# A change to a kernel

A Trainium2 kernel in raw Bass for eight cores. Each change is traced through the code before it is run; then its result is given, and at the end why.

## The inputs

From the reference program:

~~~python
kernel_name = 'mk_decoder_postln_d2_seqx_r8_70b428'
~~~

The reference program's inputs, by name, type and shape, before any split over the cores:

~~~text
x: float32 [8, 256, 128]
ctx_1024: float32 [8, 512, 128]
L0_attn_Wq: float32 [128, 128]
L0_attn_bq: float32 [128]
L0_attn_Wk: float32 [128, 128]
L0_attn_bk: float32 [128]
L0_attn_Wv: float32 [128, 128]
L0_attn_bv: float32 [128]
L0_attn_Wo: float32 [128, 128]
L0_attn_norm_w: float32 [8]
L0_xattn_Wq: float32 [128, 128]
L0_xattn_bq: float32 [128]
L0_xattn_Wk: float32 [128, 128]
L0_xattn_bk: float32 [128]
L0_xattn_Wv: float32 [128, 128]
L0_xattn_bv: float32 [128]
L0_xattn_Wo: float32 [128, 128]
L0_xattn_bo: float32 [128]
L0_ffn_w1: float32 [512, 128]
L0_ffn_conv_w: float32 [512, 1, 3]
L0_ffn_conv_b: float32 [512]
L0_ffn_w2: float32 [128, 512]
L1_attn_wq: float32 [128, 128]
L1_attn_wk: float32 [128, 128]
L1_attn_wv: float32 [128, 128]
L1_attn_wgq: float32 [128, 64]
L1_attn_wgk: float32 [128, 64]
L1_attn_wgv: float32 [128, 64]
L1_attn_r_out_w: float32 [64, 128]
L1_attn_gate_local_w: float32 [16, 8]
L1_attn_gate_remote_w: float32 [16, 8]
L1_attn_w_out: float32 [128, 128]
L1_xattn_ln_g: float32 [128]
L1_xattn_ln_b: float32 [128]
L1_xattn_cln_g: float32 [128]
L1_xattn_cln_b: float32 [128]
L1_xattn_Wq: float32 [128, 1024]
L1_xattn_Wkv: float32 [128, 128]
L1_xattn_Wo: float32 [1024, 128]
L1_xattn_Wff1: float32 [128, 1024]
L1_xattn_Wff2: float32 [512, 128]
L1_ffn_up: float32 [8, 256, 128]
L1_ffn_gate: float32 [8, 256, 128]
L1_ffn_down: float32 [8, 128, 256]
L1_ffn_router: float32 [8, 128]
L1_ffn_w_up_s: float32 [256, 128]
L1_ffn_w_gate_s: float32 [256, 128]
L1_ffn_w_down_s: float32 [128, 256]
~~~

## The kernel

This version passes the check below. Parts that the changes do not touch are left out, as marked.

~~~python
from contextlib import ExitStack
import numpy as np
import concourse.bass as bass
from concourse import mybir
F32 = mybir.dt.float32
F16 = mybir.dt.float16
BF16 = mybir.dt.bfloat16
ALU = mybir.AluOpType
ACT = mybir.ActivationFunctionType
AX = mybir.AxisListType
NCORES, S, D, SC = 8, 256, 128, 512
P = 128
NT = S // P
NK = SC // P
# ... lines 15 to 18 left out
HID = 512
# ... lines 20 to 22 left out
XH, XD = 16, 64
# ... lines 24 to 48 left out
SINGLE_PS = {name: n + 1 for n, name in enumerate(("kc", "rmsT", "v1", "wsum", "cnT", "xk", "xv", "g", "rt", "us"))}
CAUSAL_COUNT, causal_made = {}, [0, 0]
for t_ in range(2):
    for i_ in range(UNITS[t_]):
        if on_diagonal(t_, i_):
            causal_made[on_pool(t_, i_)] += 1
            CAUSAL_COUNT[t_, i_] = causal_made[on_pool(t_, i_)]
# ... lines 56 to 62 stand in the diff
AT_01 = (2, 2, 5, 5, 6, 6, 7, 1, 1, 2, 3, 4, 8, 8, 10)
AT_10 = (0, 1, 2, 3, 4, 4, 5, 5)
AT_11 = (0, 3, 2, 8, 0, 1, 3, 3, 9)
AT_20 = (0, 1, 1, 2, 4, 5)
# ... lines 67 to 71 left out
def tile(t):
    return slice(t * P, t * P + P)
# ... lines 74 to 79 left out
W_LOADS = (
# ... lines 81 to 83 left out
    [("xk", 128), ("xv", 64), ("xq", XH * XD), ("xo", XH * XD), ("ff1", 2 * HID), ("ff2", HID)],
# ... lines 85 to 88 left out
R_LOADS = ([("b0", 384), ("nw", DH), ("nws", DH)], [("bv1", 128), ("bo1", 128), ("cb", HID), ("gates", 256)])
# ... lines 90 to 94 left out
def decoder_program(nc, x, ctx, w, w12, rows, convrows, cst, out):
    with ExitStack() as st:
        def sb(name, shape, dt=F32):
            return st.enter_context(nc.sbuf_tensor(name, shape, dt))
# ... lines 99 to 102 left out
        sig = Signals()
# ... lines 104 to 129 left out
        wcl = sb("wcl", [P, 4])
        ident = sb("ident", [P, P])
        ident16 = sb("ident16", [P, P], F16)
        identb = sb("identb", [P, P], BF16)
        ones = sb("ones", [P, P])
# ... lines 135 to 141 left out
        def weight(name):
            a, b = W_AT[name]
            return W[:, a:b]
        def row(name):
            a, b = R_AT[name]
            return R[:, a:b]
# ... lines 148 to 156 left out
        X = sb("X", [P, NT, D])
        Y = sb("Y", [P, NT, D])
        XN = sb("XN", [P, NT, D])
        XT = sb("XT", [P, S])
        ZT = sb("ZT", [P, S])
        XNT = sb("XNT", [P, S])
        CTXT = sb("CTXT", [P, S])
        CNT = sb("CNT", [P, SC])
# ... lines 165 to 191 left out
        HT = sb("HT", [P, NT, HID], BF16)
# ... lines 193 to 203 left out
        KHL = sb("KHL", [P, SC], F16)
        KHX = sb("KHX", [P, SC], F16)
# ... lines 206 to 227 left out
        PS = st.enter_context(nc.psum_tensor("PS", [P, 8, 512], F32))
        def bank(k, lo=0, n=512):
            return PS[:, k, lo:lo + n]
        def sm(a, n):
            return SM[:, a:a + n]
        STATS, MV, VAR, VAR2, RSTD, RSTD2 = 0, 36, 48, 54, 486, 492
        SSUM, RMS2, QMAX = 64, 128, 416
        AMAX, INV, SCALE, DESCALE = 192, 194, 196, 198
# ... lines 236 to 252 left out
        def _(sp):
# ... lines 254 to 270 left out
            for t in range(NT):
                sp.wait_ge(sig["out"], t + 1)
                sp.dma_start(out[:, t, :], X[:, t, :]).then_inc(sig["stored"], 16)
            sp.wait_ge(sig["stored"], 16 * NT)
        @block.tensor
        def _(pe):
# ... lines 277 to 279 left out
            def single(name):
                done_once[0] += 1
                assert SINGLE_PS[name] == done_once[0]
                return sig["single_ps"], 1
# ... lines 284 to 290 left out
            def transpose_tile(src, t, name, ready, n):
                pe.wait_ge(sig[ready], n)
                tr(bank(t, 0, P), src[:, t, :], ident[:]).then_inc(sig[name], 1)
# ... lines 294 to 299 left out
            def keep_warm(place, k=None):
                n = scored[0]
                if FILL.get(place) and k is None and n >= 2:
                    pe.wait_ge(sig["p"], n - 1)
                for _ in range(FILL.get(place, 0)):
                    mm(bank(4 + n % 2 if k is None else k, 0, P), identb[:], identb[:], start=True, stop=True)
# ... lines 306 to 352 left out
            def weigh(L, t, i):
# ... lines 354 to 366 left out
                for j in range(HG):
                    a = g * HG * ROWS + j * ROWS
                    ins = mm(PS[j * ROWS:(j + 1) * ROWS, 6 + t, 0:nq], VP[L][:, kt, a:a + ROWS], PN[:, n % RING, j * nq:(j + 1) * nq],
                             start=i == 0, stop=i == UNITS[t] - 1, skip_group_check=True)
                if L:
                    for j in range(HG):
                        ins = mm(PS[j * ROWS:(j + 1) * ROWS, 6 + t, P:P + nq], ONE8[:, g * ROWS:(g + 1) * ROWS],
                                 PN[:, n % RING, j * nq:(j + 1) * nq], start=False, stop=i == UNITS[t] - 1, skip_group_check=True)
                ins.then_inc(sig["pv_ps"], 1)
            def square_scales():
                pe.wait_ge(sig["rms"], 1)
                pe.wait_ge(sig["qkT"], 2)
                for t in range(NT):
                    ins = tr(bank(0, t * P, P), RMSQ[:, t, :], ident[:])
                ins.then_inc(*single("rmsT"))
# ... lines 382 to 388 left out
            def attention(L, t, side=(), at=()):
                for i in range(UNITS[t] + LAG[2 * L + t]):
                    keep_warm((L, t, i))
# ... lines 392 to 394 left out
                        scores(L, t, i)
                    if i >= LAG[2 * L + t]:
                        weigh(L, t, i - LAG[2 * L + t])
                    for step in [s for s, a in zip(side, at) if a == i]:
# ... lines 399 to 409 stand in the diff
                pe.wait_ge(sig["xT"], 2 + t + 1)
                mm(bank(t, P, P), weight("q1"), XT[:, tile(t)], start=True, stop=True).then_inc(sig["qc_ps"], 1)
            def query_stack(t):
                pe.wait_ge(sig["qc"], t + 1)
# ... lines 414 to 417 left out
            def to_second(t):
                return [nothing, lambda: out_project(0, t), lambda: x_transpose(t, "x1", 0),
                        lambda: queries1(t), lambda: query_stack(t)]
            def to_ffn(t):
# ... lines 422 to 428 stand in the diff
                ins = mm(bank(2 + t), XST[:, t * P + k:t * P + k + P], WC[:, k, :], start=False, stop=k == 2)
                if k == 2:
                    ins.then_inc(sig["h_ps"], 1)
            pe.wait_ge(sig["pool_set"], 1)
            keep_warm("start")
            pe.wait_ge(sig["ident"], 1)
# ... lines 435 to 437 left out
            for t in range(NT):
                keep_warm(("qkv", t))
                pe.wait_ge(sig["xT"], t + 1)
                mm(bank(2 + t, 0, 384), XT[:, tile(t)], weight("qkv0"), start=True, stop=True).then_inc(sig["qkv_ps"], 1)
            transpose_tiles(CTX, 6, "cT_ps", "ctx_in", (16, 16))
            def stacks(t):
                keep_warm(("stacks", t))
                pe.wait_ge(sig["ident"], 2)
# ... lines 446 to 450 left out
            def keys1():
# ... lines 452 to 454 left out
                mm(bank(2, 0, S), weight("k1"), CTXT[:], start=True, stop=True).then_inc(*single("kc"))
# ... lines 456 to 460 left out
            def values1():
                pe.wait_ge(sig["qkT"], 4)
                for t in range(NT):
                    ins = mm(bank(1, t * P, P), CTXT[:, tile(t)], weight("v1"), start=True, stop=True)
                ins.then_inc(*single("v1"))
            def weight_sums():
                pe.wait_ge(sig["wabs"], 1)
                pe.wait_ge(sig["v1"], 1)
                mm(bank(1, 0, 2), ones[:], wsum[:], start=True, stop=True).then_inc(*single("wsum"))
# ... lines 470 to 479 left out
            keep_warm(("ffn", 1))
            turn()
            hidden_tap(0, 2)
            for k in range(3):
                hidden_tap(1, k)
            pe.wait_ge(sig["cn"], 1)
# ... lines 486 to 509 stand in the diff
                mm(bank(t, P, P), weight("q2"), XT[:, tile(t)], start=True, stop=True)
                mm(bank(t, 2 * P, P), weight("k2"), XT[:, tile(t)], start=True, stop=True).then_inc(sig["qc_ps"], 1)
            def stacks2(t):
# ... lines 513 to 518 stand in the diff
                pe.wait_ge(sig["q"], 2 + t + 1)
                mm(bank(t, 0, P), XT[:, tile(t)], weight("v2"), start=True, stop=True)
                for a in range(2):
                    ins = mm(bank(t, P + a * P, P), WGT[:, a, :], XT[:, tile(t)], start=True, stop=True)
                ins.then_inc(sig["v2_ps"], 1)
            def latent_stacks():
# ... lines 525 to 527 left out
                mm(PS[0:64, 1, 0:S], weight("gq"), XT[:], start=True, stop=True)
                mm(PS[0:64, 1, S:S + NL], weight("gk"), XP[:, 0:NL], start=True, stop=True)
                mm(PS[:, 1, S + NL:S + 2 * NL], XP[:], weight("gv"), start=True, stop=True).then_inc(*single("g"))
# ... lines 531 to 539 left out
            def latent_transpose(t):
                pe.wait_ge(sig["lp"], t + 1)
                for c in range(4):
                    ins = tr(bank(LATENT_BANK[t], c * P, P), LP[:, t, c * P:c * P + P], ident[:])
# ... lines 544 to 549 left out
            def latent_back(t):
                pe.wait_ge(sig["rem"], t + 1)
                tr(PS[0:64, LATENT_BANK[t], 0:P], REM[:, t, :], ident[:]).then_inc(sig["remT_ps"], 1)
            def latent_out():
                pe.wait_ge(sig["remT"], NT)
                mm(bank(LATENT_BANK[1], 0, S), weight("rout")[0:64, :], REMT[:], start=True, stop=True).then_inc(sig["rem2_ps"], 1)
            def latents():
                return [lambda f=f: [f(t) for t in range(NT)] for f in (latent_scores, latent_transpose, latent_weigh, latent_back)] + [latent_out]
            def to_wide(t):
                return [nothing, lambda: out_project(2, t),
                        lambda: transpose_tile(XN, t, "xnT_ps", "xn", t + 1)]
            for n, step in enumerate([lambda: x_transpose(0, "x3", 2), lambda: queries_keys2(0), lambda: x_transpose(1, "x3", 2),
                                      lambda: stacks2(0), lambda: values2(0)] + lead(2, 0)):
                keep_warm(("window", n))
                step()
            attention(2, 0, [lambda: queries_keys2(1), lambda: stacks2(1), lambda: values2(1), latent_stacks] + lead(2, 1), AT_20)
            attention(2, 1, latents() + [nothing] + to_wide(0), AT_21)
            def first_wide_q(t):
                pe.wait_ge(sig["xnT"], t + 1)
                mm(bank(FIRST_Q_BANK[t], t * P, P), weight("xq")[:, 0:P], XNT[:, tile(t)], start=True, stop=True).then_inc(sig["xq0_ps"], 1)
            def wide_q(c):
                if c > 1:
                    pe.wait_ge(sig["ql"], 1 if c == 2 else c)
                mm(bank(q_bank(c), 0, S), weight("xq")[:, c * P:c * P + P], XNT[:], start=True, stop=True).then_inc(sig["xq_ps"], 1)
            def wide_max(c, m):
# ... lines 575 to 583 left out
                mm(bank(1 + n % 2 if n else 3), QHI[:, c, m * P:m * P + P], KHL[:], start=True, stop=True).then_inc(sig["xmx_ps"], 1)
            def wide_max_pair(c, m):
# ... lines 586 to 588 left out
                for k, keys in enumerate((KHL, KHX)):
                    rows_ = slice(XD * k, XD * k + XD)
                    mm(bank(1 + (n + k) % 2), QHI[rows_, c, (m + k) * P:(m + k) * P + P], keys[rows_, :], start=True, stop=True).then_inc(
                        sig["xmx_ps"], 1)
            def wide_row(c):
                pe.wait_ge(sig["xmax"], 4 * c + 4)
                for m in range(4):
                    ins = mm(PS[0:1, 6, m * P:m * P + P], NMW[:, c, m:m + 1], ident16[:], start=True, stop=True)
                ins.then_inc(sig["row_ps"], 1)
            def wide_scores(c, kt):
                n = NK * c + kt
                if kt == 0:
                    pe.wait_ge(sig["row"], c + 1)
# ... lines 602 to 605 left out
                mm(o, KHL[:, kt * P:kt * P + P], QHI[:, c, :], start=True, stop=False)
                mm(o, KHX[:, kt * P:kt * P + P], QX[:, c, :], start=False, stop=True).then_inc(sig["sx_ps"], 1)
            def wide_weigh(c):
                pe.wait_ge(sig["px"], NK * c + NK)
# ... lines 610 to 630 left out
            def wide_ff(i):
# ... lines 632 to 639 left out
                mm(bank(o, S, S), weight("ff1")[:, HID + i * P:HID + i * P + P], XNT[:], start=True, stop=True).then_inc(sig["ff_ps"], 1)
# ... lines 641 to 693 left out
            pe.wait_ge(sig["px"], NP * NK)
# ... lines 695 to 700 left out
            ins.then_inc(*single("rt"))
            for c in range(4):
                ins = mm(bank(2 + c // 2, (c % 2) * S, S), weight("ugs")[:, c * P:c * P + P], XT[:], start=True, stop=True)
            ins.then_inc(*single("us"))
# ... lines 705 to 726 left out
            for c in range(2):
                for t in range(NT):
                    for e in range(NE):
                        pe.wait_ge(sig["hme"], c * NE // 2 + e // 2 + 1)
                        ins = mm(bank(2 + t, 0, P), HME[:, c, e, tile(t)], weight("down")[:, (c * NE + e) * D:(c * NE + e + 1) * D],
# ... lines 732 to 735 left out
        def _(act):
# ... lines 737 to 740 left out
            def copy_xT(n, t=None):
                act.wait_ge(sig["xT_ps"], n)
                if t is None:
                    f(XT[:], bank(0, 0, S), ACT.Copy).then_inc(*did("xT"))
                else:
                    f(XT[:, tile(t)], bank(t, 0, P), ACT.Copy).then_inc(*did("xT"))
# ... lines 747 to 762 left out
            def copy_queries(k, n, t):
                act.wait_ge(sig["q_ps"], n)
                f(QT[:, :, tile(t)], bank(k).rearrange("p (g n) -> p g n", g=NG), ACT.Copy).then_inc(*did("q"))
# ... lines 766 to 768 left out
            def copy_xsT(t):
                act.wait_ge(sig["xsT_ps"], t + 1)
                f(XST[:, 1 + t * P:1 + t * P + P], bank(t, 0, P), ACT.Copy).then_inc(*did("xsT"))
# ... lines 772 to 777 left out
            def high_queries(t):
                act.wait_ge(sig["roped" if t == 0 else "roped_pool"], 1)
                for n, (e, parts) in enumerate(((KE, slice(0, 2)), (QE, slice(0, 3, 2)))):
                    f(e[:, t].rearrange("p h (a e) -> p h a e", e=DH)[:, :, parts, :],
                      QR[:, t, (1 - n) * D:(2 - n) * D].rearrange("p (h e) -> p h e", e=DH).unsqueeze(2).to_broadcast([P, NH, 2, DH]),
                      ACT.Copy).then_inc(*did("qkhi"))
# ... lines 784 to 786 left out
            def stacks(t):
                act.wait_ge(sig["qkT_ps"], t + 1)
                for n, dst in ((1, K0), (0, Q0)):
                    f(dst[:, :, tile(t)], bank(t).bitcast(F16)[:, n * 512:n * 512 + 512].rearrange("p (g n) -> p g n", g=NG),
                      ACT.Copy).then_inc(*did("qkT"))
# ... lines 792 to 797 left out
            def square_scales():
                act.wait_ge(sig["single_ps"], SINGLE_PS["rmsT"])
                f(RMST[:], bank(0, 0, S), ACT.Copy).then_inc(*did("rmsT"))
            high_queries(0)
            act.wait_ge(sig["cT_ps"], 1)
            f(CTXT[:], bank(6, 0, S), ACT.Copy).then_inc(*did("cT"))
# ... lines 804 to 814 left out
                f(TH[:, t], bank(2 + t), ACT.Tanh, scale=0.5).then_inc(*did("th"))
            act.wait_ge(sig["hscale"], 1)
            f(U[:, 0, :], U[:, 0, :], ACT.Identity, scale=sm(SCALE, 1), bias=RNDS[:, 0:1]).then_inc(*did("rounded"))
            act.wait_ge(sig["rounded"], 1)
# ... lines 819 to 830 stand in the diff
            def gates2(t):
                act.wait_ge(sig["v2"], t + 1)
                f(GATE[:, :, tile(t)], bank(t, P, 2 * P).rearrange("p (a n) -> p a n", a=2), ACT.Tanh, scale=0.5).then_inc(*did("gate"))
            def latent_exp(t):
                act.wait_ge(sig["ls"], t + 1)
                f(LP[:, t], LP[:, t], ACT.Exp, scale=float(DH) ** -0.5).then_inc(*did("lp"))
            def latent_copy(t):
                act.wait_ge(sig["lpT_ps"], t + 1)
                f(LPT[:, t], bank(LATENT_BANK[t]), ACT.Copy).then_inc(*did("lpT"))
            def latent_back(t):
                act.wait_ge(sig["remT_ps"], t + 1)
                f(REMT[:, tile(t)], PS[0:64, LATENT_BANK[t], 0:P], ACT.Copy).then_inc(*did("remT"))
# ... lines 843 to 848 left out
            def to_wide(t):
                return [nothing, nothing, lambda: normed(t)]
            def latent_queries():
                act.wait_ge(sig["latkv"], 1)
                f(GQT[:], PS[0:64, 1, 0:S], ACT.Copy).then_inc(*did("gqT"))
# ... lines 854 to 859 left out
            attention(2, 1, latents() + [nothing] + to_wide(0), AT_21)
            def high_half(c, h, k, part, name):
                for to in range(2):
                    f(QHI[to * XD:(to + 1) * XD, c, h * S + part.start:h * S + part.stop], PS[h * XD:(h + 1) * XD, k, part], ACT.Copy).then_inc(
# ... lines 864 to 869 left out
            for step in to_wide(1):
# ... lines 871 to 876 left out
            def wide_row(c):
                act.wait_ge(sig["row_ps"], c + 1)
                f(QX[0:1, c, :], PS[0:1, 6, :], ACT.Copy).then_inc(*did("row"))
            def wide_exp(c, kt):
                act.wait_ge(sig["sx_ps"], NK * c + kt + 1)
# ... lines 882 to 884 left out
                f(PX[:, c % 2, kt, :], bank(3 + (NK * c + kt) % 2), ACT.Exp, scale=float(XD) ** -0.5, bias=LN_LIFT[:]).then_inc(*did("px"))
# ... lines 886 to 890 left out
            for c in range(NP):
                for kt in range(NK):
# ... lines 893 to 909 left out
        def _(pool):
            g_ = nc.gpsimd
            did = Steps("pool_step")
            def settle():
                pool.wait_ge(*did.latest())
            for m in (ident, identb, ident16):
# ... lines 916 to 918 left out
            for m, name in ((ident, "ident"), (identb, "pool_set"), (ident16, "ident")):
# ... lines 920 to 926 left out
            g_.memset(ones[:], 1.0).then_inc(*did("pool_set"))
            g_.memset(VP[0][:], 0.0).then_inc(*did("vp_set"))
            def inverse_root(width, b=0, again=False):
                pool.wait_ge(sig["var"], did.count.get("rstd", 0) + 1)
                if again:
                    g_.tensor_tensor(sm(RSTD2 + b, width), sm(VAR2 + b, width), powm[:, 0:width], ALU.pow).then_inc(*did("rstd2"))
                g_.tensor_tensor(sm(RSTD + b, width), sm(VAR + b, width), powm[:, 0:width], ALU.pow).then_inc(*did("rstd"))
# ... lines 934 to 970 left out
            g_.memset(KHX[0:64, :], 0.0).then_inc(*did())
# ... lines 972 to 976 left out
            g_.memset(KHX[0:1, :], 1.0).then_inc(*did("wide_set"))
# ... lines 978 to 984 left out
            def rotated():
# ... lines 986 to 994 left out
                g_.tensor_tensor(QR[:, 1], QR[:, 1], ROT[:, 1], ALU.add).then_inc(*did("roped_pool"))
# ... lines 996 to 998 left out
                g_.tensor_tensor(KE[:, 1, :, 16:24], kk, KE[:, 1, :, 0:8], ALU.subtract).then_inc(*did())
                pool.wait_ge(sig["qkhi"], 4)
                g_.tensor_tensor(QE[:, 1, :, 8:16], qq, QE[:, 1, :, 0:8], ALU.subtract).then_inc(*did("qe_pool"))
# ... lines 1002 to 1006 left out
            def ternary(n):
                pool.wait_ge(sig["wcl"], 1)
                t = TERN[:, n, :]
                g_.tensor_scalar(t, RAW12[:, n * HID:(n + 1) * HID], wcl[:, 2 + n:3 + n], ROUND, ALU.mult, ALU.add).then_inc(*did())
                settle()
                g_.tensor_scalar(t, t, -ROUND, 1.0, ALU.add, ALU.min).then_inc(*did())
                settle()
                if n == 0:
                    g_.tensor_scalar(t, t, -1.0, wcl[:, 0:1], ALU.max, ALU.mult).then_inc(*did("tern"))
# ... lines 1016 to 1023 left out
            inverse_root(NK, CTX_BLOCK)
# ... lines 1025 to 1031 left out
            def wide_sums(c):
                if c >= 2:
                    pool.wait_ge(sig["den_ps"], c - 1)
                pool.wait_ge(sig["px"], NK * c + 2)
                g_.tensor_tensor(XS[:, c % 2], PX[:, c % 2, 0], PX[:, c % 2, 1], ALU.add).then_inc(*did())
                for kt in range(2, NK):
                    settle()
                    pool.wait_ge(sig["px"], NK * c + kt + 1)
                    g_.tensor_tensor(XS[:, c % 2], XS[:, c % 2], PX[:, c % 2, kt], ALU.add).then_inc(*did("xadd" if kt == NK - 1 else None))
                settle()
                g_.tensor_tensor(halves(XS[:, c % 2], 1), XS[:, c % 2], halves(XS[:, c % 2], 0), ALU.subtract).then_inc(*did("xsum"))
# ... lines 1043 to 1048 left out
        def _(dve):
            v = nc.vector
            did = Steps("dve_step")
            def settle():
                dve.wait_ge(*did.latest())
            def norm_stats(src, tiles, block=0, again=False):
                for t in tiles:
                    v.bn_stats(sm(STATS + 6 * (block + t), 6), src[:, t, :]).then_inc(*did())
                settle()
                v.memset(sm(PAD, 1), 0.0)
                for t in tiles:
                    v.bn_aggr(sm(MV + 2 * (block + t), 2), sm(STATS + 6 * (block + t), 6)).then_inc(*did())
                settle()
                b, n = block + tiles[0], len(tiles)
                var = sm(MV + 2 * b, 2 * n).rearrange("p (t a) -> p t a", a=2)[:, :, 1]
                if again:
                    v.tensor_scalar(sm(VAR2 + b, n), var, 1.0 + EPS, EPS * EPS, ALU.mult, ALU.add).then_inc(*did())
                v.tensor_scalar(sm(VAR + b, n), var, EPS, None, ALU.add).then_inc(*did("var"))
                return did.count["var"]
            def norm_apply(dst, src, tiles, n, name, root=None):
                dve.wait_ge(sig["rstd" if root is None else "rstd2"], n)
                for t in tiles:
                    v.tensor_scalar(dst[:, t, :], src[:, t, :], sm(MV + 2 * t, 1), sm((RSTD if root is None else root) + t, 1), ALU.subtract, ALU.mult).then_inc(*did(name))
                settle()
            norms = {}
            def residual(L, t):
                dve.wait_ge(sig["o_ps"], 2 * L + t + 1)
                ps = bank(t, P, P)
                if L == 0:
                    v.scalar_tensor_tensor(out=Y[:, t, :], in0=XIN[:, t, :], scalar=2.0, in1=ps, op0=ALU.mult, op1=ALU.add).then_inc(*did())
# ... lines 1079 to 1088 stand in the diff
                    v.tensor_scalar(K4[L % 2][:, j, :, tile(t)], src[:, :, tile(t)], const("head")[:, j:j + 1], None, ALU.mult).then_inc(
                        *did(f"k4_{L}" if j == HG - 1 else None))
            def causal(t, i):
                n = unit(0, t, i)[0]
# ... lines 1093 to 1111 left out
            def maxima(L, t, g):
                for u in range(g * PER_GROUP[t], (g + 1) * PER_GROUP[t]):
# ... lines 1114 to 1117 left out
                    v.tensor_reduce(rows_, bank(2 + m % 2, 0, nh * nk).rearrange("p (j n) -> p j n", j=nh), AX.X, ALU.max,
                                    negate=True).then_inc(*did("max"))
            def shift(L, t, g):
                dve.wait_ge(sig["nmT_ps"], groups_before(L, t) + g + 1)
                q = QT[:, g, tile(t)]
                v.tensor_tensor(q, q, bank(t).bitcast(F16)[:, 0:P], ALU.add).then_inc(*did("qs"))
# ... lines 1124 to 1139 left out
            dve.wait_ge(sig["ident"], 2)
# ... lines 1141 to 1146 left out
            for dst, src, nw in ((cosw, "cos", "nw"), (sinw, "sin", "nws")):
                v.tensor_tensor(dst[:], const(src).rearrange("p (t e) -> p t e", t=NT),
                                row(nw).unsqueeze(1).to_broadcast([P, NT, DH]), ALU.mult).then_inc(*did())
            def scaled(t):
                dve.wait_ge(sig["qkv_ps"], t + 1)
                v.tensor_tensor(QK[:, t], bank(2 + t, 0, 2 * D), row("b0")[:, 0:2 * D], ALU.add).then_inc(*did("qk"))
                settle()
                qmax, inv = sm(QMAX + 32 * t, 32), sm(RMS2 + 32 * t, 32)
                heads = QK[:, t].rearrange("p (a e) -> p a e", e=DH)
                v.tensor_reduce(qmax, heads, AX.X, ALU.max, apply_absolute_value=True).then_inc(*did())
# ... lines 1157 to 1164 left out
            def raw_values(t):
                v.tensor_tensor(V0[:, t], bank(2 + t, 2 * D, D), row("b0")[:, 2 * D:3 * D], ALU.add).then_inc(*did("qkv_used"))
            def rotated():
# ... lines 1168 to 1175 left out
                v.tensor_tensor(QR[:, 0], QR[:, 0], ROT[:, 0], ALU.add).then_inc(*did("roped"))
# ... lines 1177 to 1179 left out
                v.tensor_tensor(KE[:, 0, :, 16:24], kk, KE[:, 0, :, 0:8], ALU.subtract).then_inc(*did())
                dve.wait_ge(sig["qkhi"], 2)
                v.tensor_tensor(QE[:, 0, :, 8:16], qq, QE[:, 0, :, 0:8], ALU.subtract).then_inc(*did("qe"))
# ... lines 1183 to 1185 left out
            def squared_norms():
                dve.wait_ge(sig["sq"], NT)
                v.tensor_reduce(sm(SSUM, 64), SQ[:].rearrange("p t (a e) -> p (t a) e", e=DH), AX.X, ALU.add).then_inc(*did())
                v.tensor_tensor(sm(QMAX, 64), sm(QMAX, 64), sm(QMAX, 64), ALU.mult).then_inc(*did())
                settle()
                v.tensor_scalar(sm(SSUM, 64), sm(SSUM, 64), 1.0 / DH, RMS_EPS, ALU.mult, ALU.add).then_inc(*did())
                settle()
                v.reciprocal(sm(SSUM, 64), sm(SSUM, 64)).then_inc(*did())
                settle()
                v.scalar_tensor_tensor(out=sm(RMS2, 64), in0=sm(SSUM, 64), scalar=1.0 / LIFT, in1=sm(QMAX, 64), op0=ALU.mult,
                                       op1=ALU.mult).then_inc(*did())
                settle()
            def first_values():
                dve.wait_ge(sig["vp_set"], 1)
                for t in range(NT):
                    rk = sm(RMS2 + 32 * t + NH, NH).rearrange("p (g j) -> p g j", j=HG)
                    v.tensor_tensor(value_places(0, t), by_head(V0[:, t]),
                                    rk.unsqueeze(3).to_broadcast([P, NG, HG, DH]), ALU.mult).then_inc(*did("v0" if t else None))
                for t in range(NT):
                    v.tensor_copy(RMSQ[:, t, :].rearrange("p (j g e) -> p j g e", j=HG, e=DH),
                                  sm(RMS2 + 32 * t, NH).rearrange("p (g j) -> p j g", j=HG).unsqueeze(3).to_broadcast([P, HG, NG, DH])).then_inc(
                                      *did("rms" if t else None))
            def low_keys():
                dve.wait_ge(sig["kc_hi"], 1)
                v.scalar_tensor_tensor(out=HL[:, 1, KEYS_, :], in0=bank(2, 0, S), scalar=column(4), in1=HL[:, 0, KEYS_, :],
                                       op0=ALU.add, op1=ALU.subtract).then_inc(*did("kc"))
            def raw_values1():
                dve.wait_ge(sig["single_ps"], SINGLE_PS["v1"])
                dve.wait_ge(sig["rows_in1"], 16)
                dve.wait_ge(sig["vp_set"], 2)
                for t in range(NT):
                    v.tensor_tensor(value_places(1, t), by_head(bank(1, t * P, P)), by_head(row("bv1")), ALU.add).then_inc(*did("v1" if t else None))
            def weight_sums():
                dve.wait_ge(sig["w12_in"], 16)
                for n in range(2):
                    v.tensor_reduce(wsum[:, n:n + 1], RAW12[:, n * HID:(n + 1) * HID], AX.X, ALU.add,
                                    apply_absolute_value=True).then_inc(*did("wabs" if n else None))
            def weight_scales():
                dve.wait_ge(sig["single_ps"], SINGLE_PS["wsum"])
                v.tensor_scalar(wcl[:, 0:2], bank(1, 0, 2), 1.0 / (D * HID), 1e-5, ALU.mult, ALU.max).then_inc(*did())
                settle()
                v.reciprocal(wcl[:, 2:4], wcl[:, 0:2]).then_inc(*did("wcl"))
                settle()
            def first_out(t):
                weighed(0, t)
                dve.wait_ge(sig["rmsT"], 1)
                v.tensor_tensor(ZT[:, tile(t)], bank(6 + t, 0, P), RMST[:, tile(t)], ALU.mult).then_inc(*did("zT"))
            def low_queries1(t):
                dve.wait_ge(sig["qc_hi"], t + 1)
                v.scalar_tensor_tensor(out=HL[:, 1, QUERIES, tile(t)], in0=bank(t, P, P), scalar=column(5), in1=HL[:, 0, QUERIES, tile(t)],
                                       op0=ALU.add, op1=ALU.subtract).then_inc(*did("qc"))
            def to_second(t):
                return [lambda: first_out(t), lambda: residual(0, t), lambda: norm_apply(X, Y, (t,), norms[0, t], "x1"),
# ... lines 1239 to 1249 left out
            squared_norms()
            first_values()
            attention(0, 0, [nothing, lambda: first_stacks(1), low_keys], AT_00)
            attention(0, 1, [nothing, nothing, second_stacks, raw_values1, nothing, weight_sums, weight_scales] + to_second(0) + lead(1, 0) + to_second(1)[:1], AT_01)
# ... lines 1254 to 1273 stand in the diff
            def to_ffn(t):
                return [lambda: second_out(t), lambda: residual(1, t), lambda: quantised(t)]
            attention(1, 0, to_second(1)[1:] + lead(1, 1) + to_ffn(0)[:1], AT_10)
            def context_stats():
                norms["context"] = norm_stats(CTX, range(NK), CTX_BLOCK)
# ... lines 1279 to 1281 left out
            dve.wait_ge(sig["rstd"], norms["context"])
            for t in range(NK):
                b = CTX_BLOCK + t
                v.tensor_scalar(CN[:, t, :], CTX[:, t, :], sm(MV + 2 * b, 1), sm(RSTD + b, 1), ALU.subtract, ALU.mult).then_inc(
                    *did("cn" if t == NK - 1 else None))
            dve.wait_ge(sig["w_in2"], 16)
            v.tensor_tensor(GPROD[:], weight("q2").unsqueeze(1).to_broadcast([P, 2, D]), row("gates").rearrange("p (a n) -> p a n", a=2),
                            ALU.mult).then_inc(*did())
            settle()
            v.tensor_reduce(WG[:], GPROD[:].rearrange("p a (h e) -> p (a h) e", e=DH), AX.X, ALU.add).then_inc(*did())
# ... lines 1292 to 1295 left out
                                  *did("wg" if a else None))
            for t in range(NT):
                dve.wait_ge(sig["th"], t + 1)
                v.scalar_tensor_tensor(out=U[:, t, :], in0=TH[:, t, :], scalar=1.0, in1=bank(2 + t), op0=ALU.add, op1=ALU.mult).then_inc(*did())
# ... lines 1300 to 1306 stand in the diff
                v.tensor_scalar(U[:, t, :], U[:, t, :], sm(SCALE + t, 1), ROUND, ALU.mult, ALU.add).then_inc(*did())
                settle()
                v.tensor_scalar(HQ[:, t, :], U[:, t, :], -ROUND, None, ALU.add).then_inc(*did("hq"))
# ... lines 1310 to 1321 stand in the diff
                                       op0=ALU.mult, op1=ALU.add).then_inc(*did())
                settle()
                norms[3, t] = norm_stats(Y, (t,))
            for t in range(NT):
                norm_apply(X, Y, (t,), norms[3, t], "x3")
            wide_values()
            def chunk_sums(t):
                dve.wait_ge(sig["xT"], 4 + t + 1)
                a = slice(t * NL // 2, (t + 1) * NL // 2)
                v.tensor_reduce(XP[:, a], XT[:, tile(t)].rearrange("p (n a) -> p n a", a=LCH), AX.X, ALU.add).then_inc(*did())
# ... lines 1332 to 1334 left out
            def low_parts2(t):
                dve.wait_ge(sig["qc_hi"], 2 + t + 1)
                v.tensor_tensor(HL[:, 1, :, tile(t)], bank(t, P, 2 * P).rearrange("p (a n) -> p a n", a=2), HL[:, 0, :, tile(t)],
                                ALU.subtract).then_inc(*did("qc"))
            def keys2(t):
                dve.wait_ge(sig["k_ps"], 2 + t + 1)
                v.tensor_scalar(KS[:, :, tile(t)], bank(6 + t).rearrange("p (g n) -> p g n", g=NG), const("one"), None, ALU.add).then_inc(*did())
# ... lines 1342 to 1346 left out
            def latent_stacks():
                dve.wait_ge(sig["single_ps"], SINGLE_PS["g"])
                dve.wait_ge(sig["latent_set"], 1)
                for a in range(2):
                    r = slice(64 * a, 64 * a + 64)
                    vals = PS[r, 1, S + NL:S + 2 * NL].rearrange("p (c b e) -> p c b e", c=4, b=2)[:, :, a, :]
                    v.tensor_scalar(VBD[r, :, 9 * a:9 * a + 8], vals, 1.0 / LCH, None, ALU.mult).then_inc(*did())
                v.tensor_tensor(GKBD[:].rearrange("p (h n) -> p h n", h=NLH), PS[0:64, 1, S:S + NL].unsqueeze(1).to_broadcast([64, NLH, NL]),
                                const("latm")[0:64, :].unsqueeze(2).to_broadcast([64, NLH, NL]), ALU.mult).then_inc(*did("latkv"))
            def latent_less_max(t):
                dve.wait_ge(sig["ls_ps"], t + 1)
                lsc = bank(LATENT_BANK[t]).rearrange("p (h n) -> p h n", n=NL)
                v.tensor_reduce(sm(LMAX + 8 * t, 8), lsc, AX.X, ALU.max).then_inc(*did())
                settle()
                v.tensor_tensor(LP[:, t].rearrange("p (h n) -> p h n", n=NL), lsc, sm(LMAX + 8 * t, 8).unsqueeze(2).to_broadcast([P, NLH, NL]),
                                ALU.subtract).then_inc(*did("ls"))
            def latent_norm(t):
                dve.wait_ge(sig["rem_ps"], t + 1)
                rsrc = bank(LATENT_BANK[t], 0, 72).rearrange("p (a e) -> p a e", e=9)
                rec = sm(LREC + 8 * t, 8)
# ... lines 1367 to 1372 left out
            def remote():
                dve.wait_ge(sig["gate"], NT)
                v.tensor_scalar(GATE[:], GATE[:], 1.0, 0.5, ALU.add, ALU.mult).then_inc(*did())
# ... lines 1376 to 1378 left out
            def third_out(t):
                weighed(2, t)
                v.tensor_tensor(REC[:, tile(t)], REC[:, tile(t)], GATE[:, 0, tile(t)], ALU.mult).then_inc(*did())
                settle()
                v.tensor_tensor(ZT[:, tile(t)], bank(6 + t, 0, P), REC[:, tile(t)], ALU.mult).then_inc(*did("zT"))
            def second_norm(t):
                norm_apply(XN, Y, (t,), t + 1, "xn", RSTD2)
# ... lines 1386 to 1391 stand in the diff
                step()
            def low_parts_and_sums():
                low_parts2(1)
                chunk_sums(0)
                chunk_sums(1)
            attention(2, 0, [low_parts_and_sums, lambda: keys2(1), lambda: values2(1), latent_stacks] + lead(2, 1), AT_20)
            attention(2, 1, latents() + [remote] + to_wide(0), AT_21)
            def first_wide_high(t):
                dve.wait_ge(sig["xq0_ps"], t + 1)
                for to in range(2):
                    v.tensor_copy(QHI[to * XD:(to + 1) * XD, 0, S + t * P:S + t * P + P], PS[XD:P, FIRST_Q_BANK[t], tile(t)]).then_inc(
                        *did("qb" if to else None))
                settle()
            def low_halves(c, k, part, name):
                for h in range(2):
                    a = slice(h * S + part.start, h * S + part.stop)
                    v.tensor_tensor(QX[64:128, c, a], PS[h * XD:(h + 1) * XD, k, part], QHI[h * XD:(h + 1) * XD, c, a], ALU.subtract).then_inc(
# ... lines 1409 to 1415 left out
            def wide_max(c, m):
                n = 4 * c + (m if c else FIRST_MAXIMA.index(m))
                dve.wait_ge(sig["xmx_ps"], n + 1)
                v.tensor_reduce(NMW[:, c, m:m + 1], bank(1 + n % 2 if n else 3), AX.X, ALU.max, negate=True).then_inc(*did("xmax"))
# ... lines 1420 to 1425 left out
            def wide_ff(i):
                dve.wait_ge(sig["fth"], i + 1)
                v.scalar_tensor_tensor(out=FTH[:, i, :], in0=FTH[:, i, :], scalar=1.0, in1=bank(FF_BANK[i], S, S), op0=ALU.add, op1=ALU.mult).then_inc(*did())
                settle()
                v.scalar_tensor_tensor(out=FF[:, i, :], in0=FTH[:, i, :], scalar=0.5, in1=bank(FF_BANK[i], 0, S), op0=ALU.mult, op1=ALU.mult).then_inc(*did("ff"))
            steps = to_wide(1)
# ... lines 1432 to 1443 left out
            for c in range(NP):
# ... lines 1445 to 1453 left out
                if c == 0:
                    for t in range(NT):
                        norm_apply(X, Y, (t,), norms[2, t], "x4")
# ... lines 1457 to 1461 left out
            v.tensor_tensor(Y[:], bank(7, 0, S).rearrange("p (t n) -> p t n", t=NT), X[:], ALU.add).then_inc(*did())
            settle()
            norm_apply(X, Y, range(NT), norm_stats(Y, range(NT)), "x5")
            dve.wait_ge(sig["single_ps"], SINGLE_PS["rt"])
            lg = bank(1, 0, NT * NE).rearrange("p (t e) -> p t e", t=NT)
            mx, first = sm(LOGMAX, 2), sm(FIRST, 2)
            eq = sm(ONEHOT, 16).rearrange("p (t e) -> p t e", t=NT)
            idx = const("idx").unsqueeze(1).to_broadcast([P, NT, NE])
            v.tensor_reduce(mx, lg, AX.X, ALU.max).then_inc(*did())
# ... lines 1471 to 1475 left out
            v.tensor_reduce(first, eq, AX.X, ALU.min).then_inc(*did())
# ... lines 1477 to 1486 left out
            v.scalar_tensor_tensor(out=ths, in0=ths, scalar=1.0, in1=bank(3), op0=ALU.add, op1=ALU.mult).then_inc(*did())
            settle()
            v.scalar_tensor_tensor(out=HS[:].rearrange("p c n -> p (c n)"), in0=ths, scalar=0.5, in1=bank(2), op0=ALU.mult, op1=ALU.mult).then_inc(*did("hs"))
            for i in range(2):
                dve.wait_ge(sig["thm"], i + 1)
                v.scalar_tensor_tensor(out=THM[:, i, :], in0=THM[:, i, :], scalar=1.0, in1=bank(i, S, S), op0=ALU.add, op1=ALU.mult).then_inc(*did())
# ... lines 1493 to 1499 left out
            for t in range(NT):
                dve.wait_ge(sig["d_ps"], t + 1)
                v.tensor_tensor(Y[:, t, :], bank(2 + t, 0, P), X[:, t, :], ALU.add).then_inc(*did())
# ... lines 1503 to 1507 left out
def kernel(**inputs):
# ... lines 1509 to 1519 left out
    pieces = dict(
# ... lines 1521 to 1527 left out
        xk=cat(wkv[:, 0:XD], wkv[:, 0:XD]), xv=wkv[:, XD:], xq=g["L1_xattn_Wq"],
# ... lines 1529 to 1562 left out
    ins = {k: nc.dram_tensor(f"in_{k}", a.shape, mybir.dt.from_np(a.dtype), kind="ExternalInput").ap() for k, a in per_core[0].items()}
# ... lines 1564 to 1568 left out
~~~

## The check

Each version is built for the chip and then run in the instruction-level simulator with its race detector on. The run must end, and the outputs must be finite and agree with the reference within bounds. A version can fail by a data race, a semaphore race, a deadlock, NaN or inf, wrong values, a read of memory that it has not written, or a refusal by the build. The simulator fills memory that was never written with NaN and refuses most reads of bytes that still belong to an earlier tile.

## Change 1, to the kernel above

~~~diff
--- before.py
+++ after.py
@@ -56,7 +56,7 @@
 HEAD_STEP = HG * ROWS + DH
 FILL = {
     'start': 10, ('qkv', 1): 1, ('stacks', 0): 28, ('stacks', 1): 1, (0, 0, 0): 49, (0, 0, 1): 8, (0, 0, 5): 8,
-    ('ffn', 1): 8, ('window', 0): 20, ('window', 4): 11, ('to_wide', 0): 8, ('to_wide', 1): 4, ('to_wide', 2): 34,
+    ('ffn', 1): 18, ('ffn', 2): 24, ('ffn', 3): 4, ('window', 0): 8, ('window', 4): 11, ('to_wide', 0): 8, ('to_wide', 1): 4, ('to_wide', 2): 34,
     'norm': 34,
 }
 AT_00 = (0, 2, 3, 4)
@@ -399,11 +399,14 @@
                         step()
             def out_project(L, t):
                 o, w_ = bank(t, P, P), weight(("o0", "o1", "o2")[L])
+                if L == 1:
+                    pe.wait_ge(sig["rows_in1"], 16)
+                    mm(o, ident[:], row("bo1"), start=True, stop=False)
                 if L == 2:
                     pe.wait_ge(sig["remg"], 1)
                     mm(o, REMG[:, tile(t)], w_, start=True, stop=False)
                 pe.wait_ge(sig["zT"], 2 * L + t + 1)
-                mm(o, ZT[:, tile(t)], w_, start=L < 2, stop=True).then_inc(sig["o_ps"], 1)
+                mm(o, ZT[:, tile(t)], w_, start=L == 0, stop=True).then_inc(sig["o_ps"], 1)
             def x_transpose(t, ready, n):
                 transpose_tile(X, t, "xT_ps", ready, t + 1)
             def queries1(t):
@@ -422,7 +425,7 @@
                 return [nothing, lambda: out_project(1, t), lambda: transpose_tile(Y, t, "xsT_ps", "xs", t + 1)]
             def hidden_bias(t):
                 pe.wait_ge(sig["max"], LAYER)
-                mm(bank(2 + t), ones[0:1, :], row("cb")[0:1, :], start=True, stop=False)
+                mm(bank(2 + t), ident[:], row("cb"), start=True, stop=False)
             def hidden_tap(t, k):
                 pe.wait_ge(sig["xsT"], 2 if (t, k) == (0, 2) or t else 1)
                 pe.wait_ge(sig["wc"], k + 1)
@@ -486,24 +489,27 @@
             for k in range(NK):
                 ins = tr(bank(6, k * P, P), CN[:, k, :], ident[:])
             ins.then_inc(*single("cnT"))
-            pe.wait_ge(sig["cnT"], 1)
-            pe.wait_ge(sig["w_in3"], 16)
-            mm(bank(7), weight("xk"), CNT[:], start=True, stop=True).then_inc(*single("xk"))
-            for k in range(NK):
-                ins = mm(bank(6, k * XD, XD), CNT[:, k * P:k * P + P], weight("xv"), start=True, stop=True)
-            ins.then_inc(*single("xv"))
-            for t in range(NT):
-                keep_warm(("hq", t), 4 + t)
+            def turn_hidden(t):
                 pe.wait_ge(sig["hq" if t else "hq_act"], 1)
                 for c in range(FFC):
                     ins = tr(bank(4 + t).bitcast(BF16)[:, c * P:c * P + P], HQ[:, t, c * P:c * P + P], identb[:])
                 ins.then_inc(sig["hT_ps"], 1)
+            keep_warm(("ffn", 2))
+            turn_hidden(0)
+            keep_warm(("ffn", 3))
+            pe.wait_ge(sig["cnT"], 1)
+            pe.wait_ge(sig["w_in3"], 16)
+            mm(bank(7), weight("xk"), CNT[:], start=True, stop=True).then_inc(*single("xk"))
+            turn_hidden(1)
             pe.wait_ge(sig["w2q"], 1)
             for t in range(NT):
                 pe.wait_ge(sig["hT"], t + 1)
                 for c in range(FFC):
                     ins = mm(bank(t, 0, P), HT[:, t, c * P:c * P + P], W2Q[:, c, :], start=c == 0, stop=c == FFC - 1)
                 ins.then_inc(sig["f_ps"], 1)
+            for k in range(NK):
+                ins = mm(bank(6, k * XD, XD), CNT[:, k * P:k * P + P], weight("xv"), start=True, stop=True)
+            ins.then_inc(*single("xv"))
             def queries_keys2(t):
                 pe.wait_ge(sig["xT"], 4 + t + 1)
                 pe.wait_ge(sig["w_in2"], 16)
@@ -513,6 +519,8 @@
                 pe.wait_ge(sig["qc"], 2 + t + 1)
                 pe.wait_ge(sig["xkv"], 1)
                 stack(t, QUERIES, t).then_inc(sig["q_ps"], 1)
+                if t:
+                    pe.wait_ge(sig["xkl"], 1)
                 stack(6 + t, KEYS_, t).then_inc(sig["k_ps"], 1)
             def values2(t):
                 pe.wait_ge(sig["wg"], 1)
@@ -819,12 +827,12 @@
             f(HQ[:, 0, :], U[:, 0, :], ACT.Identity, bias=RNDS[:, 1:2]).then_inc(*did("hq_act"))
             act.wait_ge(sig["single_ps"], SINGLE_PS["cnT"])
             f(CNT[:], bank(6), ACT.Identity, scale=column(2), bias=column(3)).then_inc(*did("cnT"))
+            for t in range(NT):
+                act.wait_ge(sig["hT_ps"], t + 1)
+                f(HT[:, t, :], bank(4 + t).bitcast(BF16)[:, 0:512], ACT.Copy).then_inc(*did("hT"))
             act.wait_ge(sig["single_ps"], SINGLE_PS["xk"])
             f(KHL[0:64, :], PS[0:64, 7, :], ACT.Copy).then_inc(*did())
             f(KHX[64:128, :], PS[64:128, 7, :], ACT.Copy).then_inc(*did("khi"))
-            for t in range(NT):
-                act.wait_ge(sig["hT_ps"], t + 1)
-                f(HT[:, t, :], bank(4 + t).bitcast(BF16)[:, 0:512], ACT.Copy).then_inc(*did("hT"))
             def high_parts2(t):
                 act.wait_ge(sig["qc_ps"], 2 + t + 1)
                 f(HL[:, 0, :, tile(t)], bank(t, P, 2 * P).rearrange("p (a n) -> p a n", a=2), ACT.Copy).then_inc(*did("qc_hi"))
@@ -1079,10 +1087,6 @@
                 else:
                     v.tensor_tensor(Y[:, t, :], ps, X[:, t, :], ALU.add).then_inc(*did())
                 settle()
-                if L == 1:
-                    dve.wait_ge(sig["rows_in1"], 16)
-                    v.tensor_tensor(Y[:, t, :], Y[:, t, :], row("bo1"), ALU.add).then_inc(*did())
-                    settle()
                 norms[L, t] = norm_stats(Y, (t,), again=L == 2)
             def head_stacks(L, t, src):
                 for j in range(HG):
@@ -1254,20 +1258,23 @@
             def second_out(t):
                 weighed(1, t)
                 v.tensor_tensor(ZT[:, tile(t)], bank(6 + t, 0, P), REC[:, tile(t)], ALU.mult).then_inc(*did("zT"))
-            def scales(t, least, back, name=None):
+            def scales(t, back, name=None):
                 col = [sm(c + t, 1) for c in (AMAX, INV, SCALE)]
-                v.tensor_scalar(col[0], col[0], least, None, ALU.max).then_inc(*did())
-                settle()
                 v.reciprocal(col[1], col[0]).then_inc(*did())
                 back()
                 settle()
                 v.tensor_scalar(col[2], col[1], 127.0, None, ALU.mult).then_inc(*did(name))
                 settle()
             def quantised(t):
-                norm_apply(X, Y, (t,), norms[1, t], "x2")
+                v.tensor_scalar(X[:, t, :], Y[:, t, :], sm(MV + 2 * t, 1), None, ALU.subtract).then_inc(*did())
+                settle()
                 v.tensor_reduce(sm(AMAX + t, 1), X[:, t, :], AX.X, ALU.max, apply_absolute_value=True).then_inc(*did())
-                settle()
-                scales(t, 1e-5, lambda: v.tensor_scalar(sm(DESCALE + t, 1), sm(AMAX + t, 1), 1.0 / 127.0, None, ALU.mult).then_inc(*did()))
+                dve.wait_ge(sig["rstd"], norms[1, t])
+                settle()
+                v.tensor_scalar(sm(AMAX + t, 1), sm(AMAX + t, 1), sm(RSTD + t, 1), 1e-5, ALU.mult, ALU.max).then_inc(*did())
+                v.tensor_scalar(X[:, t, :], X[:, t, :], sm(RSTD + t, 1), None, ALU.mult).then_inc(*did())
+                settle()
+                scales(t, lambda: v.tensor_scalar(sm(DESCALE + t, 1), sm(AMAX + t, 1), 1.0 / 127.0, None, ALU.mult).then_inc(*did()))
                 v.tensor_scalar(Y[:, t, :], X[:, t, :], sm(SCALE + t, 1), ROUND, ALU.mult, ALU.add).then_inc(*did())
                 settle()
                 v.tensor_scalar(Y[:, t, :], Y[:, t, :], -ROUND, sm(DESCALE + t, 1), ALU.add, ALU.mult).then_inc(*did("xs"))
@@ -1300,7 +1307,9 @@
                 settle()
                 v.tensor_reduce(sm(AMAX + t, 1), U[:, t, :], AX.X, ALU.max, apply_absolute_value=True).then_inc(*did())
                 settle()
-                scales(t, 2e-5, lambda: v.tensor_scalar(sm(DESCALE + t, 1), sm(AMAX + t, 1), 0.5 / 127.0, wcl[:, 1:2], ALU.mult,
+                v.tensor_scalar(sm(AMAX + t, 1), sm(AMAX + t, 1), 2e-5, None, ALU.max).then_inc(*did())
+                settle()
+                scales(t, lambda: v.tensor_scalar(sm(DESCALE + t, 1), sm(AMAX + t, 1), 0.5 / 127.0, wcl[:, 1:2], ALU.mult,
                                                         ALU.mult).then_inc(*did()), None if t else "hscale")
                 if t == 0:
                     continue
@@ -1310,12 +1319,11 @@
             def wide_keys():
                 dve.wait_ge(sig["khi"], 1)
                 dve.wait_ge(sig["wide_set"], 1)
-                v.tensor_tensor(KHL[64:128, :], PS[64:128, 7, :], KHX[64:128, :], ALU.subtract).then_inc(*did())
+                v.tensor_tensor(KHL[64:128, :], PS[64:128, 7, :], KHX[64:128, :], ALU.subtract).then_inc(*did("xkl"))
             def wide_values():
                 dve.wait_ge(sig["single_ps"], SINGLE_PS["xv"])
                 vps = bank(6, 0, NK * XD).rearrange("p (k d) -> p k d", k=NK)
                 v.tensor_copy(VX[:], vps).then_inc(*did("xkv"))
-            wide_keys()
             for t in range(NT):
                 dve.wait_ge(sig["f_ps"], t + 1)
                 v.scalar_tensor_tensor(out=Y[:, t, :], in0=bank(t, 0, P), scalar=sm(DESCALE + t, 1), in1=X[:, t, :],
@@ -1386,6 +1394,7 @@
             def to_wide(t):
                 return [lambda: third_out(t), lambda: residual(2, t), lambda: second_norm(t)]
             low_parts2(0)
+            wide_keys()
             keys2(0)
             values2(0)
             for step in lead(2, 0):
~~~

### Trace

1. Diff, in order.
   - FILL: `('ffn', 1)` 8→18, new `('ffn', 2): 24` and `('ffn', 3): 4`, `('window', 0)` 20→8.
   - PE `out_project`: for L == 1, an `ident` × `row("bo1")` matmul into bank t, columns 128..255, then the projection with start False.
   - PE `hidden_bias`: full `ident` × `row("cb")` into bank 2+t.
   - PE tail of the context block: `turn_hidden(0)` (bank 4), fills, `xk` (bank 7), `turn_hidden(1)` (bank 5), f products (banks 0, 1), `xv` (bank 6).
   - PE `stacks2(1)`: a wait on `xkl`.
   - ACT: the HT copies move before KHL/KHX.
   - DVE `residual`: the bo1 add is removed with its `rows_in1` wait.
   - DVE `scales`/`quantised`: the clamp moves out, and centring comes before the `rstd` wait.
   - DVE `wide_keys`: increments `xkl`, and runs after `low_parts2(0)`.

2. Fills. The body is `n = scored[0]`, an optional `pe.wait_ge(sig["p"], n - 1)`, then `mm(bank(4 + n % 2 if k is None else k, 0, P), identb[:], identb[:], start=True, stop=True)`. The old call in this region was `keep_warm(("hq", t), 4 + t)`, with an explicit bank and no FILL entry. The new calls `keep_warm(("ffn", 2))` and `keep_warm(("ffn", 3))` pass no k. Which bank do they hit?

3. The value of n. `attention(L, t)` calls `scores(L, t, i)` once per unit, with `UNITS[t]` units whatever L is. The body of `scores` is left out, but the wait `p >= n - 1` fits a count of units already scored: with n = 2, p ≥ 1 means unit 0 is consumed, and its bank 4+0 is free. At this place layers 0 and 1 are complete, so n = 2·(UNITS[0] + UNITS[1]). That is even for any UNITS. With NG = 4 groups, one key tile for t = 0 and two for t = 1, it is 2·(4 + 8) = 24. So 4 + n % 2 = 4.

4. `keep_warm(("ffn", 2))`: 24 matmuls into bank 4, bytes 0..511, behind p ≥ 23. The scores of unit 22, bank 4's last, are consumed by then. The transposes of `turn_hidden(0)` follow on PE, in order, into the same bank. Matmuls start and complete in program order, so nothing is lost there.

5. `turn_hidden(0)` waits on `hq_act`, then writes `bank(4 + t).bitcast(BF16)[:, c * P:c * P + P]` for c = 0..3. That is bank 4, bytes 0..1023. The last transpose increments `hT_ps` to 1.

6. Next on PE is `keep_warm(("ffn", 3))`: FILL gives 4, n is still 24 and k is None. Its wait `p >= 23` is already met. Four matmuls with start=True write bank 4, columns 0..127 in fp32, which are bytes 0..511. Those bytes hold the transposed chunks c = 0 and c = 1 of HQ tile 0.

7. Who reads them? ACT does `act.wait_ge(sig["hT_ps"], t + 1)` and then `f(HT[:, t, :], bank(4 + t).bitcast(BF16)[:, 0:512], ACT.Copy)`. For t = 0 that reads bank 4, bytes 0..1023, once `hT_ps` is 1. Does anything make PE hold the fills until this copy ends? The copy increments `hT`. PE first waits on `hT` inside the later f loop, after `xk` and `turn_hidden(1)`. Between the transposes and the fills the only wait is on `p`, which says nothing about HT. So the PE write and the ACT read of bank 4 are unordered.

8. Could parity rescue it? An odd n would send the fills to bank 5, which `turn_hidden(1)` rewrites later on PE, with no harm. But n sums two equal layers, so only an unprinted extra increment of `scored` could make it odd. The printed wait on `p` depends on scored counting units exactly, so that is unlikely.

9. Consequence. ACT reads the bank while TensorE writes it, which the Trainium skill's PSUM page describes as a bank collision even for different addresses. If the fills land first, half of the HT tile is an identity product instead of the hidden values. Either way the conflict is present on every schedule, because no semaphore separates the two.

10. `out_project(1, t)`. The bias matmul now writes bank t before the `zT` wait. For t = 0 it runs inside or after the layer-1 attention. `shift(1, 0, g)` reads bank 0 and leads to `qs`, and the scores of tile 0 come after it. The scores' wait lines are left out, so this order rests on unseen lines; no fault is claimed. The group is then start=True followed by start=False into the same columns with no start between, and it accumulates properly. The new `rows_in1` wait on PE takes over the removed DVE one.

11. `hidden_bias`: `ident` [128,128] fp32 against `row("cb")`, 512 columns, fills one bank. The operands are legal. It equals the old product if R holds rows replicated on all partitions, as `row("bo1")` was already used by DVE on full tiles.

12. `xk`, `xv`, `xkl`. Single numbering stays cnT, xk, xv. `xv` writes bank 6 after the `cnT` wait, so ACT's read of bank 6 has ended. `wide_keys` reads bank 7, and `stack(7, KEYS_, 1)` now waits on `xkl`, which closes that overwrite. `stack(6, ...)` for t = 0 waits on `xkv`, which covers `wide_values`. DVE reaches `wide_keys` after `low_parts2(0)`, which needs PE's `queries_keys2(0)` and ACT's `qc_hi`. Neither needs `xkl`, so no cycle forms.

13. ACT order: HT(1) needs `turn_hidden(1)`, which needs DVE's `hq` and the `xk` matmul, itself behind ACT's earlier `cnT`. No cycle there.

14. `quantised`: centring, settle, abs-max, then the `rstd` wait and settle. AMAX scaling and X scaling touch different bytes, and a settle follows. max|x−m|·rstd equals the old maximum up to rounding, and the 1e-5 clamp stays. In `scales`, the reciprocal and `back()` only read AMAX. The hidden branch keeps its own clamp with a settle. Sound.

15. Weighing. The certain fault is the `('ffn', 3)` fill in bank 4, unordered with ACT's copy into HT tile 0. Wrong values would follow from it, but the race detector should meet the conflict first. The remaining doubt is the unprinted body of `scores`. The forecast is a data race on PSUM bank 4.

Verdict before the run: it fails with a data race (chance of passing: 7 in 100).

### Result

The version failed with a data race.

~~~text
PsumBankConflict: PSUM bank conflict (core 0): Activation READ(PS) and the earlier PE WRITE(PS) both use PSUM bank 4, partitions 0-31, and nothing orders them: the earlier instruction is PE instruction #519 and engine Activation is only synchronized with PE instructions through #515.
Prior Instruction I-780 :  PE Matmult out=[dt.float32@PS_set+2048:[[4096, 128], [1, 128]]] in=[dt.bfloat16@identb_set:[[128, 128], [1, 128]], dt.bfloat16@identb_set:[[128, 128], [1, 128]]] start_tensor_calc=True stop_tensor_calc=True tile_size=(128, 128) tile_position=(0, 0) 
Current Instruction I-1956 : ACT Activation wait:S[hT_ps]>=1 out=[dt.bfloat16@HT_set:[[1024, 128], [1, 512]]] in=[dt.bfloat16@PS_set+4096:[[8192, 128], [1, 512]], 0, 1, 0] func=ActivationFunctionType.Copy  update:S[hT]++1
~~~

## Trying a fix

Step 7 found this. PE #519 is the last of the four `('ffn', 3)` fills (#516 to #519); Activation's `hT_ps` wait covers only #515, the last transpose. fp32 offset 2048 and bf16 offset 4096 both name bank 4. The fills need a bank without a pending read.

~~~diff
--- before.py
+++ after.py
@@ -497,5 +497,5 @@
             keep_warm(("ffn", 2))
             turn_hidden(0)
-            keep_warm(("ffn", 3))
+            keep_warm(("ffn", 3), 5)
             pe.wait_ge(sig["cnT"], 1)
             pe.wait_ge(sig["w_in3"], 16)
~~~

Bank 5 gets its HQ transposes only in `turn_hidden(1)`, later on PE. Its layer-1 scores were read by ACT before `hq_act`, on which `turn_hidden(0)` has waited, so dropping the `p` wait with an explicit bank costs no order. The fills close their own group and change no count. A second fault remains possible in the early `bo1` product or the moved `wide_keys`, whose neighbours are partly left out; both look ordered, so a pass is likely. Chance of passing: 91 in 100.

The patched version passed the check.

The run confirms that the four fills, kept and moved to bank 5, no longer conflict with the HT copy; the patched version was not run on a chip. The patch cures the fault, adds no order and gives up only the explicit `p` wait of this call. That ACT read bank 5's layer-1 scores before `hq_act` rests on left-out lines, though the run found no conflict. Deleting the FILL entry and the call would also do, at the price of the fills.

## Why change 1 failed

The rule is the message's, and the Trainium skill's PSUM page has it too: accesses by two engines to one bank and quadrant need an order. Before the change no fill stood between the transposes into bank 4 and the HT copy: `keep_warm(("hq", t), 4 + t)` came before the transposes and had no FILL entry, and PE next wrote bank 4 after its wait on `hT`.

A chip is exposed as well: overlap raises `PSUM_COLLISION`, and an early fill replaces chunks 0 and 1 of the tile (not run).

The trace in hindsight. The forecast was right, and steps 6 and 7 decided it. Step 9's "the conflict is present on every schedule" holds for the missing order; actual overlap or overwriting depends on timing. Steps 3 and 8 inferred the parity of `scored` and the count 24 from left-out lines; the result settles bank 4, not the count. The patched version keeps the changes of steps 10 to 14, and its pass settles for the simulator the open doubt of step 10 about bank t.

To carry over. When a filler matmul with a default bank is added or moved, work out its bank and check that something orders it with every other engine's access to that bank, in the quadrants it writes; a wait that guards an earlier use of the bank does not cover the new one.
